# Two gated graph-update rounds over sorted edge lists with row layer normalisation

A Trainium2 kernel in raw Bass, and a series of changes to it. Each change is traced through the code, then its result is given.

The kernel handles edges in `NB` blocks of 512 and makes two rounds over them. GpSimd gathers source and destination rows, the tensor engine transposes them and forms the gate sums in PSUM, and the scalar and vector engines apply the gates. Round 1 keeps its new rows in `h1` and scatters them into `h_table`, while normalised rows of `x` pass through four `lnbuf` slots into `out`. Round 2 gathers from `h_table`, adds `xd` as a residual, normalises four tiles per block and scatters into `out`. Each engine has its own instruction stream, and counted semaphores order the sharing of the ring slots, including sharing between instructions of one engine.

## The inputs

The reference program's inputs, by name, type and shape:

~~~text
x: float32 [100000, 128]
src: int32 [25000]
dst: int32 [25000]
L0_gnn_W_msg: float32 [2, 256, 256]
L0_gnn_b_msg: float32 [2, 256]
L0_gnn_W_ih: float32 [2, 384, 256]
L0_gnn_W_hh: float32 [2, 384, 128]
L0_gnn_b_ih: float32 [2, 384]
L0_gnn_b_hh: float32 [2, 384]
~~~

## The kernel

This version passes the check below. Parts that the changes do not touch are left out, as marked.

~~~python
from contextlib import ExitStack
import concourse.bass as bass
from concourse import mybir
P = 128
TILES = 4
SLOTS = P * TILES
RING = 4
WIDE = 8
LAG = 5
SCT_LAG = 2
LN_ROWS = 16
ACT_ROWS = 14
SKIP = float(1 << 20)
EPS = 1e-5
F32 = mybir.dt.float32
BF16 = mybir.dt.bfloat16
F32R = mybir.dt.float32r
I32 = mybir.dt.int32
ALU = mybir.AluOpType
ACT = mybir.ActivationFunctionType
def build(nc, x, src, dst, W_msg, b_msg, W_ih, W_hh, b_ih, b_hh, out):
    N, H = x.shape
    E = src.shape[0]
    assert H == P and W_msg.shape[0] == 2
    NB = -(-E // SLOTS)
    NT = NB * TILES
    EP = NB * SLOTS
    LAST = NB - 1
    BODIES1 = LAST // RING
    BODIES = LAST // WIDE
    assert NB == BODIES1 * RING + 1 == BODIES * WIDE + 1
    HALF = BODIES1 // 2
    FIRST_B = HALF * RING
    assert HALF >= 2 and BODIES1 - HALF >= 3 and SCT_LAG <= RING
    LN_FULL = N // (P * LN_ROWS)
    LN_TAIL_P = (N - LN_FULL * P * LN_ROWS) // LN_ROWS
    assert LN_TAIL_P * LN_ROWS + LN_FULL * P * LN_ROWS == N and 0 < LN_TAIL_P < P
    assert LN_FULL == 2 * (LAST - FIRST_B) == LAST
    CHUNKS = 2 * FIRST_B
    COPY = N // (CHUNKS * 16) * 16
    COPY_REST = N - COPY * CHUNKS
    assert 0 < COPY_REST < COPY and COPY_REST % 16 == 0
    LN_STEPS = 14
    assert LN_STEPS < LN_ROWS
    GUESS = float(0x5f3759df - (1 << 30) - (1 << 22))
    PAIRS_UP_TO = 2 * (LAST - 2 - FIRST_B) + 1
    assert PAIRS_UP_TO == LAST - 3
    GATES = 4 * P
    ctx = ExitStack()
    with ctx:
        def sb(name, shape, dt=F32):
            return ctx.enter_context(nc.sbuf_tensor(name, shape, dt))
        def sem(name):
            return ctx.enter_context(nc.semaphore(name))
        def sems(name, n):
            return [sem(f"{name}{k}") for k in range(n)]
        dst_s = nc.dram_tensor("dst_s", [EP + 2], I32, kind="Internal").ap()
        src_s = nc.dram_tensor("src_s", [EP], I32, kind="Internal").ap()
        h_table = nc.dram_tensor("h_table", [N, P], F32, kind="Internal").ap()
        xd_spill = nc.dram_tensor("xd_spill", [NB, P, SLOTS], F32, kind="Internal").ap()
        rows_d = nc.dram_tensor("rows_d", [3, EP], BF16, kind="Internal").ap()
        deg_d = nc.dram_tensor("deg_d", [1, EP], F32, kind="Internal").ap()
# ... lines 63 to 76 left out
        WA = [sb("WA0", [P, 3 * P]), sb("WA1", [P, 3 * P], F32R)]
        WA_lo = sb("WA_lo", [P, 3 * P], F32R)
        WD = [sb(f"WD{t}", [P, 3 * P]) for t in range(2)]
        WH = [sb("WH0", [P, 3 * P]), sb("WH1", [P, 3 * P], F32R)]
        WH_lo = sb("WH_lo", [P, 3 * P], F32R)
        WB = [sb(f"WB{t}", [96, GATES], BF16) for t in range(2)]
# ... lines 83 to 87 left out
        psS = [ctx.enter_context(nc.psum_tensor(f"psS{k}", [P, SLOTS], F32)) for k in range(2)]
        psD = [ctx.enter_context(nc.psum_tensor(f"psD{k}", [P, SLOTS], F32)) for k in range(2)]
        psG = [ctx.enter_context(nc.psum_tensor(f"psG{k}", [P, 2, GATES], F32)) for k in range(2)]
        with ExitStack() as first:
            def sb_1(name, shape):
                return first.enter_context(nc.sbuf_tensor(name, shape, F32))
# ... lines 94 to 106 left out
        def over_h1(cols, dt=F32):
            a = h1[:, off[0]:off[0] + cols]
            off[0] += cols
            return a if dt is F32 else a.bitcast(dt)
# ... lines 111 to 203 left out
        block = ctx.enter_context(nc.Block())
        def known(b):
            return isinstance(b, int)
        def at_least(b, n):
            return not known(b) or b >= n
        def body(step, wide, i):
            for u in range(wide):
                step(i * wide + u, u, i)
        def bodies(eng, step, wide, first, n, peel_last=True):
            body(step, wide, first)
            with eng.Fori(first + 1, first + n - (1 if peel_last else 0)) as i:
                body(step, wide, i)
            if peel_last:
                body(step, wide, first + n - 1)
        def round_1(eng, step_a, step_b):
            bodies(eng, step_a, RING, 0, HALF, False)
            bodies(eng, step_b, RING, HALF, BODIES1 - HALF)
            step_b(LAST, 0, BODIES1)
        def round_2(eng, step):
            bodies(eng, step, WIDE, 0, BODIES)
            step(LAST, 0, BODIES)
        def uses(R, u, i):
            return i * (R.wide // RING) + u // RING
        def stream(b, u, i, g):
            q = (b - FIRST_B) * 2 + g
            return q, (2 * u + g) % 4, (i - HALF) * 2 + u // 2
        def wait_apart(eng, semaphore, value):
            eng.wait_ge(semaphore, value)
            eng.sem_inc(sp_steps if eng.engine == mybir.EngineType.SP else pool_steps, 1)
        def cols(b):
            return bass.ds(b * SLOTS, SLOTS)
        def ln_rows(ap, s):
            if known(s) and s == LN_FULL:
                return ap[LN_FULL * P * LN_ROWS:N, :].rearrange("(p r) f -> p r f", r=LN_ROWS)
            return ap[bass.ds(s * (P * LN_ROWS), P * LN_ROWS), :].rearrange("(p r) f -> p r f", r=LN_ROWS)
        def ln_p(s):
            return LN_TAIL_P if known(s) and s == LN_FULL else P
        @block.sync
        def _(sp):
# ... lines 243 to 247 left out
            sp.dma_start(dst_s[0:1].rearrange("(a n) -> a n", a=1), pad_idx[:, 0:1]).then_inc(lists_in, 16)
            sp.dma_start(dst_s[1 + E:EP + 2].rearrange("(a n) -> a n", a=1),
                         pad_idx[:, 0:EP + 1 - E]).then_inc(lists_in, 16)
            sp.dma_start(src_s[E:EP].rearrange("(a n) -> a n", a=1),
                         pad_idx[:, P:P + EP - E]).then_inc(lists_in, 16)
            sp.wait_ge(lists_in, 80)
            for k, (a, o) in enumerate(((dst_s, 1), (dst_s, 2), (src_s, 0), (dst_s, 0))):
                sp.dma_start(raw_idx[k][:, 0:P],
                             a[o:o + P * P].rearrange("(t p) -> t p", p=P)).then_inc(idx_in, 16)
                sp.dma_start(raw_idx[k][0:NT - P, P:2 * P],
                             a[o + P * P:o + NT * P].rearrange("(t p) -> t p", p=P)).then_inc(idx_in, 16)
            for t in range(2):
                sp.dma_start(wmsg_sb[t], W_msg[t].rearrange("(c m) f -> m c f", c=2)).then_inc(w_in, 16)
# ... lines 261 to 265 left out
                sp.dma_start(bih_rep[t][64:96, :],
                             b_ih[t].rearrange("(a n) -> a n", a=1).broadcast_to([32, 3 * P])).then_inc(w_in, 16)
                sp.dma_start(bhh_rep[t][64:96, :],
                             b_hh[t].rearrange("(a n) -> a n", a=1).broadcast_to([32, 3 * P])).then_inc(w_in, 16)
            sp.wait_ge(deg_ready, 1)
            for k, t in enumerate((b_same, b_hi, b_lo)):
                sp.dma_start(rows_d[k, 0:P * P].rearrange("(t p) -> t p", p=P), t[:, 0:P]).then_inc(deg_out, 16)
                sp.dma_start(rows_d[k, P * P:EP].rearrange("(t p) -> t p", p=P),
                             t[0:NT - P, P:2 * P]).then_inc(deg_out, 16)
            sp.dma_start(deg_d[0, 0:P * P].rearrange("(t p) -> t p", p=P), f_deg[:, 0:P]).then_inc(deg_out, 16)
            sp.dma_start(deg_d[0, P * P:EP].rearrange("(t p) -> t p", p=P),
                         f_deg[0:NT - P, P:2 * P]).then_inc(deg_out, 16)
            sp.wait_ge(deg_out, 8 * 16)
            def rows_load(R, b, u):
                k = u % RING
                if at_least(b, RING):
                    sp.wait_ge(R.gated, 2 * (b - RING) + 2)
                sp.dma_start(same[k][:, :], rows_d[0:1, cols(b)].broadcast_to([P, SLOTS]))\
                  .then_inc(R.rows_in[k], 16)
                for r in (1, 2):
                    sp.dma_start(degl[k][32 * (r - 1):32 * (r - 1) + 3, :],
                                 rows_d[r:r + 1, cols(b)].broadcast_to([3, SLOTS])).then_inc(R.rows_in[k], 16)
                if R is R2:
                    sp.dma_start(deg_rep[k][:, :], deg_d[:, cols(b)].broadcast_to([P, SLOTS])).then_inc(R.rows_in[k], 16)
            def copy_chunks(b):
                for g in range(2):
                    if at_least(b, 1):
                        wait_apart(sp, copied[g], b * 16)
                    sp.dma_start(h_table[bass.ds((b * 2 + g) * COPY, COPY), :].rearrange("(a r) f -> a (r f)", a=16),
                                 x[bass.ds((b * 2 + g) * COPY, COPY), :].rearrange("(a r) f -> a (r f)", a=16))\
                      .then_inc(copied[g], 16)
            def ln_load(s, k, before):
                if not known(before) or before > 0:
                    wait_apart(sp, ln_out[k], before * 16)
                sp.dma_start(lnbuf[k][0:ln_p(s)], ln_rows(x, s)).then_inc(ln_in[k], 16)
            def ln_store(s, k):
                sp.wait_ge(ln_done, s + 1)
                sp.wait_ge(ln_done_v, s + 1)
                sp.dma_start(ln_rows(out, s), lnbuf[k][0:ln_p(s)]).then_inc(ln_out[k], 16)
            def spill(b, u, i):
                sp.wait_ge(R1.dst_in[u % RING], (uses(R1, u, i) + 1) * 16 * TILES)
                sp.dma_start(xd_spill[bass.ds(b, 1)].rearrange("a p f -> (a p) f"),
                             dstbuf[u % RING][:, :]).then_inc(spilled[u % RING], 16)
            def step_a(b, u, i):
                rows_load(R1, b + 2, u + 2)
                spill(b, u, i)
                copy_chunks(b)
            def step_b(b, u, i):
                if not known(b) or b + 2 <= LAST:
                    rows_load(R1, b + 2, u + 2)
                spill(b, u, i)
                for g in range(2):
                    q, k, before = stream(b, u, i, g)
                    if at_least(b, FIRST_B + 1):
                        ln_store(q - 2, (k + 2) % 4)
                    if not known(q) or q + 2 <= LN_FULL:
                        ln_load(q + 2, (k + 2) % 4, before + (k >= 2))
            rows_load(R1, 0, 0)
            rows_load(R1, 1, 1)
            sp.dma_start(h_table[CHUNKS * COPY:N, :].rearrange("(a r) f -> a (r f)", a=16),
                         x[CHUNKS * COPY:N, :].rearrange("(a r) f -> a (r f)", a=16)).then_inc(rest_copied, 16)
            ln_load(0, 0, 0)
            ln_load(1, 1, 0)
            round_1(sp, step_a, step_b)
            sp.wait_ge(R1.updated, 2 * NB)
            for k in (1, 2):
                sp.wait_ge(ln_out[k], LN_FULL // 4 * 16)
            for u in range(RING):
                rows_load(R2, u, u)
            ln_store(LN_FULL, 0)
            for u in range(RING):
                sp.wait_ge(spilled[u], (BODIES1 + (u == 0)) * 16)
            sp.wait_ge(ln_out[3], LN_FULL // 4 * 16)
            def xd_load(b, u):
                k = u % RING
                if at_least(b, RING):
                    sp.wait_ge(y_done, 2 * (b - RING) + 2)
                sp.dma_start(xd[k][:, :, :],
                             xd_spill[bass.ds(b, 1)].rearrange("a p (t f) -> (a p) t f", t=TILES))\
                  .then_inc(xd_in[k], 16)
            def step_2(b, u, i):
                if at_least(b, RING):
                    rows_load(R2, b, u)
                xd_load(b, u)
            round_2(sp, step_2)
        @block.gpsimd
        def _(pool):
            nc.gpsimd.memset(pad_idx[:, 0:P], -1).then_inc(pad_set, 1)
            nc.gpsimd.memset(pad_idx[:, P:2 * P], 0).then_inc(pad_set, 1)
            nc.gpsimd.memset(ident[:, :], 0.0).then_inc(consts, 1)
            pool.wait_ge(consts, 1)
            nc.gpsimd.affine_select(out=ident[:, :], in_=ident[:, :], compare_op=ALU.not_equal, fill=1.0,
                                    base=0, pattern=[[-1, P]], channel_multiplier=1).then_inc(consts, 1)
            nc.gpsimd.memset(eps_col[:, :], EPS).then_inc(consts, 1)
            def gather(buf, table, idx, k, done):
                for t in range(TILES):
                    nc.gpsimd.indirect_dma_start(
                        out=buf[:, t * P:(t + 1) * P], out_offset=None, in_=table,
                        in_offset=bass.IndirectOffsetOnAxis(ap=idx[:, k * TILES + t:k * TILES + t + 1], axis=0),
                    ).then_inc(done, 16)
            def scatter(table, buf, idx, t0, done):
                for t in range(TILES):
                    nc.gpsimd.indirect_dma_start(
                        out=table, out_offset=bass.IndirectOffsetOnAxis(ap=idx[:, t:t + 1], axis=0),
                        in_=buf[:, (t0 + t) * P:(t0 + t + 1) * P], in_offset=None,
                        bounds_check=N - 1, oob_is_err=False,
                    ).then_inc(done, 16)
            def gather_src(b, u):
                wait_apart(pool, staged, b + 1)
                if at_least(b, RING):
                    wait_apart(pool, R1.turned, b - RING + 1)
                gather(srcbuf[u % RING], x, stage[u % RING], 0, R1.src_in[u % RING])
            def gather_dst(b, u, i):
                k = u % RING
                if at_least(b, RING):
                    wait_apart(pool, R1.updated, 2 * (b - RING) + 2)
                    wait_apart(pool, spilled[k], uses(R1, u, i) * 16)
                gather(dstbuf[k], x, stage[k], 1, R1.dst_in[k])
            def scatter_1(q, k):
                wait_apart(pool, sct_staged, q + 1)
                wait_apart(pool, h1_staged, q + 1)
                scatter(h_table, sctbuf[k], stage_out[k], 0, scattered[k])
            def step_a(b, u, i):
                gather_src(b, u)
                gather_dst(b, u, i)
            def step_b(b, u, i):
                if known(b) and b == FIRST_B + SCT_LAG:
                    for g in range(2):
                        pool.wait_ge(copied[g], FIRST_B * 16)
                    pool.wait_ge(rest_copied, 16)
                gather_src(b, u)
                q, k, _ = stream(b, u, i, 0)
                if at_least(b, FIRST_B + SCT_LAG):
                    scatter_1(q - 2 * SCT_LAG, (k - 2 * SCT_LAG) % 4)
                gather_dst(b, u, i)
                if at_least(b, FIRST_B + SCT_LAG):
                    scatter_1(q + 1 - 2 * SCT_LAG, (k + 1 - 2 * SCT_LAG) % 4)
            round_1(pool, step_a, step_b)
            for j in range(2 * (LAST - FIRST_B - SCT_LAG) + 2, NB):
                scatter_1(j, j % 4)
            for k in range(4):
                pool.wait_ge(scattered[k], (LAST // 4 + (k == 0)) * 16 * TILES)
            def gather_2(b, u):
                wait_apart(pool, staged2, b + 1)
                if at_least(b, RING):
                    wait_apart(pool, R2.turned, b - RING + 1)
                gather(srcbuf[u % RING], h_table, stage[u % RING], 0, R2.src_in[u % RING])
            def scatter_2(b, u):
                wait_apart(pool, out_staged, b + 1)
                wait_apart(pool, f_done, b + 1)
                scatter(out, y[u][:, :, :].rearrange("p r f -> p (r f)"), stage_out[u], 0, final_out[u])
            def step_2(b, u, i):
                gather_2(b, u)
                if known(b) and b == LAG:
                    for k in range(4):
                        pool.wait_ge(ln_out[k], (LN_FULL // 4 + (k == 0)) * 16)
                if at_least(b, LAG):
                    scatter_2(b - LAG, (u - LAG) % WIDE)
            round_2(pool, step_2)
            for b in range(LAST - LAG + 1, LAST + 1):
                scatter_2(b, b % WIDE)
            for u in range(WIDE):
                pool.wait_ge(final_out[u], (BODIES + (u == 0)) * 16 * TILES)
        @block.tensor
        def _(pe):
            pe.wait_ge(consts, 2)
            pe.wait_ge(idx_f, 1)
            for k, f in enumerate((f_idx[2], f_node, f_out)):
                for c in range(2):
                    last = nc.tensor.transpose(psG[k % 2][:, k // 2, c * P:(c + 1) * P], f[:, c * P:(c + 1) * P],
                                               ident[:, :])
            last.then_inc(idx_t, 1)
# ... lines 438 to 452 left out
            for t in range(2):
# ... lines 454 to 457 left out
                for g in range(3):
                    last = nc.tensor.transpose(psG[t][:, 0, g * P:(g + 1) * P], whh_sb[t][:, g, :], ident[:, :])
            last.then_inc(w_t, 1)
            pe.wait_ge(w_tc, 1)
            pe.wait_ge(bm_ready, 1)
            for t in range(2):
# ... lines 464 to 486 left out
            def gates(R, w, b, u, i, groups=(0, 1)):
# ... lines 488 to 494 left out
                for g in groups:
# ... lines 496 to 498 left out
                    for t in range(2):
                        c = slice((2 * g + t) * P, (2 * g + t + 1) * P)
                        G = psG[g][:, t, :]
                        nc.tensor.matmul(G, degl[u % RING][:, c], WB[w][:, :], start=True, stop=False)
                        nc.tensor.matmul(G[:, 0:3 * P], dhT[v][:, c], WD[w][:, :], start=False, stop=False)
                        if R is R1:
                            nc.tensor.matmul(G[:, 0:3 * P], aT[v][:, c], WA[w][:, :], start=False, stop=False)
                            last = nc.tensor.matmul(G[:, P:4 * P], hT[v][:, c], WH[w][:, :], start=False, stop=True)
                        else:
                            h_hi = hT_hi[v]
                            nc.tensor.matmul(G[:, 0:3 * P], aT_hi[v][:, c], WA[w][:, :], start=False, stop=False)
                            nc.tensor.matmul(G[:, 0:3 * P], aT_hi[v][:, c], WA_lo[:, :], start=False, stop=False)
                            nc.tensor.matmul(G[:, 0:3 * P], aT_lo[v][:, c], WA[w][:, :], start=False, stop=False)
                            nc.tensor.matmul(G[:, P:4 * P], h_hi[:, c], WH[w][:, :], start=False, stop=False)
                            nc.tensor.matmul(G[:, P:4 * P], h_hi[:, c], WH_lo[:, :], start=False, stop=False)
                            last = nc.tensor.matmul(G[:, P:4 * P], hT_lo[v][:, c], WH[w][:, :], start=False, stop=True)
                    last.then_inc(R.gated, 1)
            def turn_next(R, b, u, i, dst_n):
                if not known(b) or b < LAST:
                    turn(R, b + 1, (u + 1) % R.wide, i + (u == R.wide - 1), dst_n)
            def step_a(b, u, i):
                turn_next(R1, b, u, i, 16 * TILES)
                gates(R1, 0, b, u, i)
            def step_b(b, u, i):
                gates(R1, 0, b, u, i, (0,))
                turn_next(R1, b, u, i, 16 * TILES)
                gates(R1, 0, b, u, i, (1,))
            turn(R1, 0, 0, 0, 16 * TILES)
            round_1(pe, step_a, step_b)
            def step_2(b, u, i):
                turn_next(R2, b, u, i, 1)
                gates(R2, 1, b, u, i)
            turn(R2, 0, 0, 0, 1)
            round_2(pe, step_2)
        @block.scalar
        def _(act):
            act.wait_ge(w_t, 1)
            for t in range(2):
                nc.scalar.activation(wihT[t][:, 0, :], psS[t][:, 0:3 * P], ACT.Copy)
                nc.scalar.activation(wihT[t][:, 1, :], psD[t][:, 0:3 * P], ACT.Copy)
                last = nc.scalar.activation(WH[t][:, :], psG[t][:, 0, 0:3 * P], ACT.Copy)
            last.then_inc(w_tc, 1)
            def evac(R, b, u):
                act.wait_ge(R.turned, b + 1)
                if at_least(b, 2):
                    act.wait_ge(R.gated, 2 * (b - 1))
                to = (hT if R is R1 else hT_hi)[u % 2]
                nc.scalar.activation(to[:, :], psD[u % 2][:, :], ACT.Copy).then_inc(R.hT_ready, 1)
            def a_high(b, u):
                act.wait_ge(R2.scan_a, b + 1)
                nc.scalar.activation(aT_hi[u % 2][:, :], aT[u % 2][:, :], ACT.Copy).then_inc(a_hi_ready, 1)
            def sigmoids(R, b, g):
                q = 2 * b + g
                act.wait_ge(R.gated, q + 1)
                if at_least(b, 1):
                    act.wait_ge(R.zd_done, q - 1)
                nc.scalar.activation(rz[g][:, :, :], psG[g][:, :, P:3 * P], ACT.Sigmoid).then_inc(R.rz_ready, 1)
            def tanhs(R, b, g):
                act.wait_ge(R.npre_done, 2 * b + g + 1)
                nc.scalar.activation(nn[g][:, :, :], npre[g][:, :, :], ACT.Tanh).then_inc(R.tanh_done, 1)
            def ln_apply(s, k, rows):
                act.wait_ge(ln_coef, s + 1)
                n, v = ln_p(s), k % 2
                for r in rows:
                    last = nc.scalar.activation(lnbuf[k][0:n, r, :], lnbuf[k][0:n, r, :], ACT.Identity,
                                                bias=small[v][0:n, 7, r:r + 1], scale=small[v][0:n, 6, r:r + 1])
                last.then_inc(ln_done, 1)
            def stage_h1(q, k, before):
                act.wait_ge(R1.updated, 2 * q + 2)
                if at_least(q, 4):
                    act.wait_ge(scattered[k], before * 16 * TILES)
                nc.scalar.activation(sctbuf[k][:, :], h1[:, cols(q)], ACT.Copy).then_inc(h1_staged, 1)
            def step_a(b, u, i):
                if at_least(b, 1):
                    tanhs(R1, b - 1, 1)
                evac(R1, b + 1, u + 1)
                sigmoids(R1, b, 0)
                tanhs(R1, b, 0)
                sigmoids(R1, b, 1)
            def step_b(b, u, i):
                for g in range(2):
                    q, k, before = stream(b, u, i, g)
                    if g == 0:
                        tanhs(R1, b - 1, 1)
                    else:
                        tanhs(R1, b, 0)
                        if not known(b) or b < LAST:
                            evac(R1, b + 1, u + 1)
                    if not known(q) or q <= PAIRS_UP_TO:
                        stage_h1(q, k, before)
                    elif g == 1:
                        stage_h1(b - 1, (b - 1) % 4, (b - 1) // 4)
                    sigmoids(R1, b, g)
                    if at_least(q, 1) and (not known(q) or q < LN_FULL):
                        ln_apply(q - 1, (k - 1) % 4, range(ACT_ROWS))
            evac(R1, 0, 0)
            round_1(act, step_a, step_b)
            tanhs(R1, LAST, 1)
            stage_h1(LAST, 0, LAST // 4)
            def load_h(b, u):
                if at_least(b, RING):
                    act.wait_ge(R2.updated, 2 * (b - RING) + 2)
                nc.scalar.activation(dstbuf[u % RING][:, :], h1[:, cols(b)], ACT.Copy)\
                  .then_inc(R2.dst_in[u % RING], 1)
            def f_sqrt(b, v):
                act.wait_ge(f_w, b + 1)
                nc.scalar.activation(small[v][:, 4, 0:TILES], small[v][:, 3, 0:TILES], ACT.Sqrt,
                                     bias=eps_col[:, :], scale=0.25).then_inc(f_sd, 1)
            def f_apply(b, u, tiles):
                act.wait_ge(f_coef, b + 1)
                v = u % 2
                for t in tiles:
                    last = nc.scalar.activation(y[u][:, t, :], y[u][:, t, :], ACT.Identity,
                                                bias=small[v][:, 7, t:t + 1], scale=small[v][:, 5, t:t + 1])
                if tiles[-1] == TILES - 1:
                    last.then_inc(f_done, 1)
            for u in range(RING):
                act.wait_ge(spilled[u], (BODIES1 + (u == 0)) * 16)
            for u in range(RING):
                load_h(u, u)
            for s in (LN_FULL - 1, LN_FULL):
                ln_apply(s, s % 4, range(ACT_ROWS))
            act.wait_ge(R1.gated, 2 * NB)
            evac(R2, 0, 0)
            for k in range(4):
                act.wait_ge(scattered[k], (LAST // 4 + (k == 0)) * 16 * TILES)
            a_high(0, 0)
            def step_2(b, u, i):
                if not known(b) or b < LAST:
                    evac(R2, b + 1, u + 1)
                if at_least(b, 1):
                    tanhs(R2, b - 1, 1)
                sigmoids(R2, b, 0)
                if at_least(b, 3):
                    f_apply(b - 3, (u - 3) % WIDE, (2, 3))
                if not known(b) or b < LAST:
                    a_high(b + 1, u + 1)
                if at_least(b, 2):
                    f_sqrt(b - 2, (u - 2) % 2)
                sigmoids(R2, b, 1)
                tanhs(R2, b, 0)
                if not known(b) or b + RING - 1 <= LAST and b >= 1:
                    load_h(b + RING - 1, u + RING - 1)
                if at_least(b, 2):
                    f_apply(b - 2, (u - 2) % WIDE, (0, 1))
            round_2(act, step_2)
            tanhs(R2, LAST, 1)
            f_apply(LAST - 2, (LAST - 2) % WIDE, (2, 3))
            for b in (LAST - 1, LAST):
                f_sqrt(b, b % 2)
                f_apply(b, b % WIDE, range(TILES))
        @block.vector
        def _(dve):
            links = [0]
            def link(ins):
                links[0] += 1
                ins.then_inc(prep_v, 1)
                dve.wait_ge(prep_v, links[0])
            for k in range(RING):
                nc.vector.memset(degl[k][0:64, :], 0.0)
# ... lines 659 to 669 left out
            for k in range(4):
                nc.vector.tensor_copy(f_idx[k][:, 0:P], raw_idx[k][:, 0:P])
                last = nc.vector.tensor_copy(f_idx[k][0:NT - P, P:2 * P], raw_idx[k][0:NT - P, P:2 * P])
            link(last)
            link(nc.vector.tensor_tensor(f_same, f_idx[0], f_idx[1], ALU.is_equal))
# ... lines 675 to 683 left out
            for k in range(3):
                last = nc.vector.tensor_copy(
                    idx_all[:, :, k, :], psG[k % 2][:, k // 2, 0:NT].rearrange("p (b t) -> p b t", t=TILES))
            link(last)
            def stage_idx(b, u, ready, scat=False):
                d, a = (stage_out, slice(2, 3)) if scat else (stage, slice(0, 2))
                nc.vector.tensor_copy(d[u][:, :].rearrange("p (b k t) -> p b k t", b=1, t=TILES),
                                      idx_all[:, bass.ds(b, 1), a, :]).then_inc(ready, 1)
# ... lines 692 to 713 left out
            link(nc.vector.tensor_copy(b_hi, f_deg))
            nc.vector.tensor_tensor(b_lo, f_deg, b_hi, ALU.subtract).then_inc(deg_ready, 1)
            dve.wait_ge(w_in, 2 * 7 * 16)
            for t in range(2):
                for c in range(2):
                    last = nc.vector.tensor_copy(bm_rep[t][:, c, :], bm_col[t][:, c:c + 1].broadcast_to([P, 96]))
            last.then_inc(bm_ready, 1)
            dve.wait_ge(w_tc, 1)
            dve.wait_ge(idx_ready, 1)
            dve.wait_ge(w_c, 1)
# ... lines 724 to 751 left out
            def scan_src(R, b, u, i):
                v = u % 2
                dve.wait_ge(R.rows_in[u % RING], (uses(R, u, i) + 1) * (48 if R is R1 else 64))
                dve.wait_ge(R.turned, b + 1)
                if at_least(b, 2):
                    dve.wait_ge(R.gated, 2 * (b - 1))
                if at_least(b, 1):
                    dve.wait_ge(R.scan_a, b)
                nc.vector.tensor_tensor_scan(aT[v][:, :], same[u % RING][:, :], psS[v][:, :],
                                             aT[1 - v][:, SLOTS - 1:SLOTS], ALU.mult, ALU.add).then_inc(R.scan_a, 1)
            def scan_dst(R, b, u):
                v = u % 2
                dve.wait_ge(R.hT_ready, b + 1)
                if R is R1:
                    if at_least(b, 1):
                        dve.wait_ge(R.scanned, b)
                    nc.vector.tensor_tensor_scan(dhT[v][:, :], same[u % RING][:, :], psD[v][:, :],
                                                 dhT[1 - v][:, SLOTS - 1:SLOTS], ALU.mult, ALU.add)\
                      .then_inc(R.scanned, 1)
                else:
                    nc.vector.tensor_tensor(dhT[v][:, :], deg_rep[u % RING][:, :], psD[v][:, :], ALU.mult)\
                      .then_inc(R.scanned, 1)
            def h_low(b, u):
                v = u % 2
                dve.wait_ge(R2.hT_ready, b + 1)
                nc.vector.tensor_tensor(hT_lo[v][:, :], psD[v][:, :], hT_hi[v][:, :].bitcast(F32),
                                        ALU.subtract)
            def a_low(b, u):
                v = u % 2
                dve.wait_ge(a_hi_ready, b + 1)
                nc.vector.tensor_tensor(aT_lo[v][:, :], aT[v][:, :], aT_hi[v][:, :].bitcast(F32), ALU.subtract)\
                  .then_inc(a_lo_ready, 1)
            def gate_hn(R, b, g):
                dve.wait_ge(R.rz_ready, 2 * b + g + 1)
                nc.vector.tensor_tensor(npre[g][:, :, :], rz[g][:, :, 0:P], psG[g][:, :, 3 * P:4 * P],
                                        ALU.mult).then_inc(R.rh_done, 1)
            def add_inn(R, b, g):
                dve.wait_ge(R.rh_done, 2 * b + g + 1)
                nc.vector.tensor_tensor(npre[g][:, :, :], npre[g][:, :, :], psG[g][:, :, 0:P],
                                        ALU.add).then_inc(R.npre_done, 1)
            def candidate(R, b, g):
                gate_hn(R, b, g)
                add_inn(R, b, g)
            def h_minus_n(R, b, u, g):
                h = dstbuf[u % RING][:, g * 2 * P:(g + 1) * 2 * P].rearrange("p (t f) -> p t f", t=2)
                dve.wait_ge(R.tanh_done, 2 * b + g + 1)
                nc.vector.tensor_tensor(dd[g][:, :, :], h, nn[g][:, :, :], ALU.subtract).then_inc(R.diff_done, 1)
            def times_z(R, b, g):
                dve.wait_ge(R.diff_done, 2 * b + g + 1)
                nc.vector.tensor_tensor(dd[g][:, :, :], rz[g][:, :, P:2 * P], dd[g][:, :, :], ALU.mult)\
                  .then_inc(R.zd_done, 1)
            def plus_n(R, b, g, to):
                dve.wait_ge(R.zd_done, 2 * b + g + 1)
                nc.vector.tensor_tensor(to, nn[g][:, :, :], dd[g][:, :, :], ALU.add).then_inc(R.updated, 1)
            def update(R, b, u, g, to, between=None):
                h_minus_n(R, b, u, g)
                if between:
                    between()
                times_z(R, b, g)
                plus_n(R, b, g, to)
            def h1_group(b, g):
                return h1[:, bass.ds(b * SLOTS + g * 2 * P, 2 * P)].rearrange("p (t f) -> p t f", t=2)
            def ln_chain_step(s, k, c):
                n, S, T = ln_p(s), small[k % 2], st[k % 2]
                row = [S[0:n, j, :] for j in range(8)]
                if c == 0:
                    dve.wait_ge(ln_bn, s + 1)
                    if at_least(s, 2):
                        dve.wait_ge(ln_done, s - 1)
                    nc.vector.tensor_tensor(row[0], T[0:n, :, 1], T[0:n, :, 4], ALU.add)
                    nc.vector.tensor_tensor(row[1], T[0:n, :, 1], T[0:n, :, 4], ALU.subtract)
# ... lines 823 to 846 left out
            def ln_apply(s, k):
                n, v = ln_p(s), k % 2
                dve.wait_ge(ln_coef, s + 1)
                for r in range(ACT_ROWS, LN_ROWS):
                    last = nc.vector.tensor_scalar(lnbuf[k][0:n, r, :], lnbuf[k][0:n, r, :],
                                                   small[v][0:n, 6, r:r + 1], small[v][0:n, 7, r:r + 1],
                                                   ALU.mult, ALU.add)
                last.then_inc(ln_done_v, 1)
# ... lines 855 to 864 left out
            def next_indices(b, u, i):
                dve.wait_ge(R1.src_in[u % RING], (uses(R1, u, i) + 1) * 16 * TILES)
                dve.wait_ge(R1.dst_in[u % RING], (uses(R1, u, i) + 1) * 16 * TILES)
                stage_idx(b + RING, u % RING, staged)
            def sct_indices(q, k, before):
                if at_least(q, 4):
                    dve.wait_ge(scattered[k], before * 16 * TILES)
                stage_idx(q, k, sct_staged, scat=True)
            def step_a(b, u, i):
                next_indices(b, u, i)
                scan_src(R1, b + 1, (u + 1) % RING, i + (u == RING - 1))
                if at_least(b, 1):
                    update(R1, b - 1, u - 1, 1, h1_group(b - 1, 1))
                candidate(R1, b, 0)
                scan_dst(R1, b + 1, u + 1)
                update(R1, b, u, 0, h1_group(b, 0))
                candidate(R1, b, 1)
            def step_b(b, u, i):
# ... lines 883 to 885 left out
                for g in range(2):
# ... lines 887 to 889 left out
                    elif g == 1:
                        sct_indices(b - 1, (b - 1) % 4, (b - 1) // 4)
                    streams = not known(q) or q < LN_FULL
                    if streams:
                        ln_stats(q, k, before, range(LN_STEPS))
                    if more and g == 1:
                        scan_src(R1, b + 1, (u + 1) % RING, i + (u == RING - 1))
                        scan_dst(R1, b + 1, u + 1)
# ... lines 898 to 902 left out
                    candidate(R1, b, g)
                    if streams and at_least(q, 1):
                        ln_apply(q - 1, (k - 1) % 4)
            dve.wait_ge(w_ready, 1)
# ... lines 907 to 911 left out
            for u in range(RING):
                stage_idx(u, u, staged2)
            ln_stats(LN_FULL, 0, LN_FULL // 4, range(LN_ROWS))
            ln_apply(LN_FULL - 1, (LN_FULL - 1) % 4)
            for c in range(LN_STEPS):
                ln_chain_step(LN_FULL, 0, c)
            ln_apply(LN_FULL, 0)
            dve.wait_ge(R1.scanned, NB)
            for k in range(2):
                last = nc.vector.memset(aT[k][:, SLOTS - 1:SLOTS], 0.0)
            link(last)
            for u in range(RING):
                dve.wait_ge(scattered[u], (LAST // 4 + (u == 0)) * 16 * TILES)
            dve.wait_ge(ln_out[1], LN_FULL // 4 * 16)
            def residual(b, u, i, g):
                k = u % RING
                if known(b) and b == 0 and g == 0:
                    for j in (0, 3):
                        dve.wait_ge(ln_out[j], (LN_FULL // 4 + (j == 0)) * 16)
                if g == 0:
                    dve.wait_ge(xd_in[k], uses(R2, u, i) * 16 + 16)
                    if not known(i) or i > 0:
                        dve.wait_ge(final_out[u], i * 16 * TILES)
                dve.wait_ge(R2.updated, 2 * b + g + 1)
                nc.vector.tensor_tensor(y[u][:, 2 * g:2 * g + 2, :], hout[g][:, :, :], xd[k][:, 2 * g:2 * g + 2, :],
                                        ALU.add)\
                  .then_inc(y_done, 1)
            def y_stats(b, u, g):
                dve.wait_ge(y_done, 2 * b + g + 1)
                for t in (2 * g, 2 * g + 1):
                    last = nc.vector.bn_stats(st[u % 2][:, t, :], y[u][:, t, :])
                if g == 1:
                    last.then_inc(f_bn, 1)
            def moments_1(b, v):
                S, T = small[v][:, :, 0:TILES], st[v][:, 0:TILES, :]
                dve.wait_ge(f_bn, b + 1)
                if at_least(b, 2):
                    dve.wait_ge(f_done, b - 1)
                nc.vector.tensor_tensor(S[:, 0, :], T[:, :, 1], T[:, :, 4], ALU.add)
                nc.vector.tensor_tensor(S[:, 1, :], T[:, :, 1], T[:, :, 4], ALU.subtract)
                nc.vector.tensor_tensor(S[:, 2, :], T[:, :, 2], T[:, :, 5], ALU.add).then_inc(f_sum, 1)
            def moments_2(b, v):
                S = small[v][:, :, 0:TILES]
                dve.wait_ge(f_sum, 2 * b + 1)
                nc.vector.tensor_tensor(S[:, 1, :], S[:, 1, :], S[:, 1, :], ALU.mult).then_inc(f_sum, 1)
            def moments_3(b, v):
                S = small[v][:, :, 0:TILES]
                dve.wait_ge(f_sum, 2 * b + 2)
                nc.vector.scalar_tensor_tensor(out=S[:, 3, :], in0=S[:, 2, :], scalar=4.0 / P, in1=S[:, 1, :],
                                               op0=ALU.mult, op1=ALU.add).then_inc(f_w, 1)
            def finish_1(b, v):
                dve.wait_ge(f_sd, b + 1)
                nc.vector.reciprocal(small[v][:, 5, 0:TILES], small[v][:, 4, 0:TILES]).then_inc(f_rs, 1)
            def finish_2(b, v):
                S = small[v][:, :, 0:TILES]
                dve.wait_ge(f_rs, b + 1)
                nc.vector.scalar_tensor_tensor(out=S[:, 7, :], in0=S[:, 0, :], scalar=-0.5, in1=S[:, 5, :],
                                               op0=ALU.mult, op1=ALU.mult).then_inc(f_coef, 1)
            def step_2(b, u, i):
                more = not known(b) or b < LAST
                prev = at_least(b, 1)
                pu, pi = (u - 1) % WIDE, i - (u == 0)
                if not known(b) or b + RING <= LAST:
                    dve.wait_ge(R2.src_in[u % RING], (uses(R2, u, i) + 1) * 16 * TILES)
                    stage_idx(b + RING, u % RING, staged2)
                if not known(i) or i > 0:
                    dve.wait_ge(final_out[u], i * 16 * TILES)
                stage_idx(b, u, out_staged, scat=True)
                if more:
                    scan_src(R2, b + 1, u + 1 if u + 1 < WIDE else 0, i + (u + 1 == WIDE))
                if prev:
                    h_minus_n(R2, b - 1, pu, 1)
                gate_hn(R2, b, 0)
                if prev:
                    times_z(R2, b - 1, 1)
                if more:
                    h_low(b + 1, u + 1)
                add_inn(R2, b, 0)
                if more:
                    scan_dst(R2, b + 1, u + 1)
                if prev:
                    plus_n(R2, b - 1, 1, hout[1][:, :, :])
                if more:
                    a_low(b + 1, u + 1)
                if prev:
                    residual(b - 1, pu, pi, 1)
                if at_least(b, 2):
                    finish_1(b - 2, u % 2)
                if prev:
                    y_stats(b - 1, pu, 1)
                gate_hn(R2, b, 1)
                if at_least(b, 2):
                    finish_2(b - 2, u % 2)
                h_minus_n(R2, b, u, 0)
                add_inn(R2, b, 1)
                if prev:
                    moments_1(b - 1, pu % 2)
                times_z(R2, b, 0)
                if prev:
                    moments_2(b - 1, pu % 2)
                plus_n(R2, b, 0, hout[0][:, :, :])
                if prev:
                    moments_3(b - 1, pu % 2)
                residual(b, u, i, 0)
                y_stats(b, u, 0)
            scan_src(R2, 0, 0, 0)
            h_low(0, 0)
            scan_dst(R2, 0, 0)
            a_low(0, 0)
            round_2(dve, step_2)
            update(R2, LAST, 0, 1, hout[1][:, :, :])
            residual(LAST, 0, BODIES, 1)
            y_stats(LAST, 0, 1)
            moments_1(LAST, 0)
            moments_2(LAST, 0)
            moments_3(LAST, 0)
            for b in (LAST - 1, LAST):
                finish_1(b, b % 2)
                finish_2(b, b % 2)
_INS = ["x", "src", "dst", "L0_gnn_W_msg", "L0_gnn_b_msg", "L0_gnn_W_ih", "L0_gnn_W_hh", "L0_gnn_b_ih", "L0_gnn_b_hh"]
def kernel(**inputs):
# ... lines 1033 to 1038 left out
    for name in _INS:
        a = np.ascontiguousarray(inputs[name])
        arrays[f"in_{name}"] = a
        args.append(nc.dram_tensor(f"in_{name}", a.shape, mb.dt.from_np(a.dtype), kind="ExternalInput").ap())
    out = nc.dram_tensor("out_rows", arrays["in_x"].shape, mb.dt.float32, kind="ExternalOutput").ap()
# ... lines 1044 to 1047 left out
~~~

## The check

Each version is built for the chip and then run in the instruction-level simulator with its race detector on. The run must end, and the outputs must be finite and agree with the reference within bounds. A version can fail by a data race (a PSUM bank conflict among them), a semaphore race, a deadlock, NaN or inf, wrong values, a read of memory that it has not written, or a refusal by the build. The simulator fills memory that was never written with NaN and refuses most reads of bytes that still belong to an earlier tile.

## Change 1, to the kernel above

~~~diff
--- before.py
+++ after.py
@@ -327,15 +327,12 @@
             ln_load(0, 0, 0)
             ln_load(1, 1, 0)
             round_1(sp, step_a, step_b)
-            sp.wait_ge(R1.updated, 2 * NB)
-            for k in (1, 2):
-                sp.wait_ge(ln_out[k], LN_FULL // 4 * 16)
-            for u in range(RING):
-                rows_load(R2, u, u)
             ln_store(LN_FULL, 0)
             for u in range(RING):
                 sp.wait_ge(spilled[u], (BODIES1 + (u == 0)) * 16)
-            sp.wait_ge(ln_out[3], LN_FULL // 4 * 16)
+            for k in range(4):
+                sp.wait_ge(ln_out[k], (LN_FULL // 4 + (k == 0)) * 16)
+            sp.wait_ge(R1.updated, 2 * NB)
             def xd_load(b, u):
                 k = u % RING
                 if at_least(b, RING):
@@ -344,8 +341,7 @@
                              xd_spill[bass.ds(b, 1)].rearrange("a p (t f) -> (a p) t f", t=TILES))\
                   .then_inc(xd_in[k], 16)
             def step_2(b, u, i):
-                if at_least(b, RING):
-                    rows_load(R2, b, u)
+                rows_load(R2, b, u)
                 xd_load(b, u)
             round_2(sp, step_2)
         @block.gpsimd
@@ -414,11 +410,10 @@
                 wait_apart(pool, out_staged, b + 1)
                 wait_apart(pool, f_done, b + 1)
                 scatter(out, y[u][:, :, :].rearrange("p r f -> p (r f)"), stage_out[u], 0, final_out[u])
+            for k in range(4):
+                pool.wait_ge(ln_out[k], (LN_FULL // 4 + (k == 0)) * 16)
             def step_2(b, u, i):
                 gather_2(b, u)
-                if known(b) and b == LAG:
-                    for k in range(4):
-                        pool.wait_ge(ln_out[k], (LN_FULL // 4 + (k == 0)) * 16)
                 if at_least(b, LAG):
                     scatter_2(b - LAG, (u - LAG) % WIDE)
             round_2(pool, step_2)
@@ -551,7 +546,7 @@
                 q = 2 * b + g
                 act.wait_ge(R.gated, q + 1)
                 if at_least(b, 1):
-                    act.wait_ge(R.zd_done, q - 1)
+                    act.wait_ge(R.updated, q - 1)
                 nc.scalar.activation(rz[g][:, :, :], psG[g][:, :, P:3 * P], ACT.Sigmoid).then_inc(R.rz_ready, 1)
             def tanhs(R, b, g):
                 act.wait_ge(R.npre_done, 2 * b + g + 1)
@@ -629,21 +624,20 @@
                 if at_least(b, 1):
                     tanhs(R2, b - 1, 1)
                 sigmoids(R2, b, 0)
-                if at_least(b, 3):
-                    f_apply(b - 3, (u - 3) % WIDE, (2, 3))
                 if not known(b) or b < LAST:
                     a_high(b + 1, u + 1)
                 if at_least(b, 2):
                     f_sqrt(b - 2, (u - 2) % 2)
+                tanhs(R2, b, 0)
+                if at_least(b, 2):
+                    f_apply(b - 2, (u - 2) % WIDE, (0, 1))
                 sigmoids(R2, b, 1)
-                tanhs(R2, b, 0)
                 if not known(b) or b + RING - 1 <= LAST and b >= 1:
                     load_h(b + RING - 1, u + RING - 1)
                 if at_least(b, 2):
-                    f_apply(b - 2, (u - 2) % WIDE, (0, 1))
+                    f_apply(b - 2, (u - 2) % WIDE, (2, 3))
             round_2(act, step_2)
             tanhs(R2, LAST, 1)
-            f_apply(LAST - 2, (LAST - 2) % WIDE, (2, 3))
             for b in (LAST - 1, LAST):
                 f_sqrt(b, b % 2)
                 f_apply(b, b % WIDE, range(TILES))
@@ -922,12 +916,11 @@
             link(last)
             for u in range(RING):
                 dve.wait_ge(scattered[u], (LAST // 4 + (u == 0)) * 16 * TILES)
-            dve.wait_ge(ln_out[1], LN_FULL // 4 * 16)
+            dve.wait_ge(ln_done, LN_FULL + 1)
+            for k in range(4):
+                dve.wait_ge(ln_out[k], (LN_FULL // 4 + (k == 0)) * 16)
             def residual(b, u, i, g):
                 k = u % RING
-                if known(b) and b == 0 and g == 0:
-                    for j in (0, 3):
-                        dve.wait_ge(ln_out[j], (LN_FULL // 4 + (j == 0)) * 16)
                 if g == 0:
                     dve.wait_ge(xd_in[k], uses(R2, u, i) * 16 + 16)
                     if not known(i) or i > 0:
@@ -982,37 +975,37 @@
                 if prev:
                     h_minus_n(R2, b - 1, pu, 1)
                 gate_hn(R2, b, 0)
-                if prev:
-                    times_z(R2, b - 1, 1)
                 if more:
                     h_low(b + 1, u + 1)
                 add_inn(R2, b, 0)
                 if more:
                     scan_dst(R2, b + 1, u + 1)
                 if prev:
-                    plus_n(R2, b - 1, 1, hout[1][:, :, :])
+                    times_z(R2, b - 1, 1)
                 if more:
                     a_low(b + 1, u + 1)
                 if prev:
-                    residual(b - 1, pu, pi, 1)
+                    plus_n(R2, b - 1, 1, hout[1][:, :, :])
                 if at_least(b, 2):
                     finish_1(b - 2, u % 2)
                 if prev:
-                    y_stats(b - 1, pu, 1)
-                gate_hn(R2, b, 1)
+                    residual(b - 1, pu, pi, 1)
                 if at_least(b, 2):
                     finish_2(b - 2, u % 2)
                 h_minus_n(R2, b, u, 0)
+                if prev:
+                    y_stats(b - 1, pu, 1)
+                times_z(R2, b, 0)
+                if prev:
+                    moments_1(b - 1, pu % 2)
+                plus_n(R2, b, 0, hout[0][:, :, :])
+                if prev:
+                    moments_2(b - 1, pu % 2)
+                gate_hn(R2, b, 1)
+                residual(b, u, i, 0)
                 add_inn(R2, b, 1)
                 if prev:
-                    moments_1(b - 1, pu % 2)
-                times_z(R2, b, 0)
-                if prev:
-                    moments_2(b - 1, pu % 2)
-                plus_n(R2, b, 0, hout[0][:, :, :])
-                if prev:
                     moments_3(b - 1, pu % 2)
-                residual(b, u, i, 0)
                 y_stats(b, u, 0)
             scan_src(R2, 0, 0, 0)
             h_low(0, 0)
~~~

The change moves the second round's first `rows_load` calls and the `ln_out` waits, makes `sigmoids` wait on `updated`, and reorders `step_2` on the scalar and vector engines. Two things are to be checked: whether the new orders of `step_2` let every wait between the two engines be met, and whether each second-round write to `same`, `degl`, `deg_rep` and `xd` follows the last earlier access to its bytes.

In block b the scalar engine runs `evac`, `tanhs(R2, b - 1, 1)`, `sigmoids(R2, b, 0)`, `a_high`, `f_sqrt`, `tanhs(R2, b, 0)`, half of `f_apply`, then `sigmoids(R2, b, 1)`, which waits for `updated` 2b. The vector engine gives 2b in `plus_n(R2, b - 1, 1, ...)`. Up to there it needs `tanh_done` 2b, `rz_ready` 2b+1, `hT_ready` b+2 and `a_hi_ready` b+2, all raised by the first four calls. `finish_1` follows `f_sqrt`, and `finish_2` gives the `f_coef` that `f_apply` awaits. `gate_hn(R2, b, 1)`, which needs `sigmoids(R2, b, 1)`, stands later, so no circle closes. In round 1, `update` puts `plus_n` straight behind `times_z`, with no scalar wait between.

Before `round_2` the sync engine waits for every `ln_out` and `spilled` total and for `R1.updated` 2 * NB. That count lies behind the last round-1 gates, which consume `degl` and both scans of `same`. From block 4 on, `rows_load` waits for `R2.gated` 2(b-4)+2, and `xd_load` for `y_done` 2(b-4)+2, given by the slot's last `residual`. Each load follows its slot's last reader.

Verdict: it passes the check.

Result: the version passed the check.

## Change 2, on top of change 1

~~~diff
--- before.py
+++ after.py
@@ -330,9 +330,7 @@
             ln_store(LN_FULL, 0)
             for u in range(RING):
                 sp.wait_ge(spilled[u], (BODIES1 + (u == 0)) * 16)
-            for k in range(4):
-                sp.wait_ge(ln_out[k], (LN_FULL // 4 + (k == 0)) * 16)
-            sp.wait_ge(R1.updated, 2 * NB)
+            sp.wait_ge(ln_out[3], LN_FULL // 4 * 16)
             def xd_load(b, u):
                 k = u % RING
                 if at_least(b, RING):
@@ -599,14 +597,13 @@
                 act.wait_ge(f_w, b + 1)
                 nc.scalar.activation(small[v][:, 4, 0:TILES], small[v][:, 3, 0:TILES], ACT.Sqrt,
                                      bias=eps_col[:, :], scale=0.25).then_inc(f_sd, 1)
-            def f_apply(b, u, tiles):
+            def f_apply(b, u):
                 act.wait_ge(f_coef, b + 1)
                 v = u % 2
-                for t in tiles:
+                for t in range(TILES):
                     last = nc.scalar.activation(y[u][:, t, :], y[u][:, t, :], ACT.Identity,
                                                 bias=small[v][:, 7, t:t + 1], scale=small[v][:, 5, t:t + 1])
-                if tiles[-1] == TILES - 1:
-                    last.then_inc(f_done, 1)
+                last.then_inc(f_done, 1)
             for u in range(RING):
                 act.wait_ge(spilled[u], (BODIES1 + (u == 0)) * 16)
             for u in range(RING):
@@ -628,19 +625,17 @@
                     a_high(b + 1, u + 1)
                 if at_least(b, 2):
                     f_sqrt(b - 2, (u - 2) % 2)
+                sigmoids(R2, b, 1)
                 tanhs(R2, b, 0)
-                if at_least(b, 2):
-                    f_apply(b - 2, (u - 2) % WIDE, (0, 1))
-                sigmoids(R2, b, 1)
                 if not known(b) or b + RING - 1 <= LAST and b >= 1:
                     load_h(b + RING - 1, u + RING - 1)
                 if at_least(b, 2):
-                    f_apply(b - 2, (u - 2) % WIDE, (2, 3))
+                    f_apply(b - 2, (u - 2) % WIDE)
             round_2(act, step_2)
             tanhs(R2, LAST, 1)
             for b in (LAST - 1, LAST):
                 f_sqrt(b, b % 2)
-                f_apply(b, b % WIDE, range(TILES))
+                f_apply(b, b % WIDE)
         @block.vector
         def _(dve):
             links = [0]
@@ -986,26 +981,26 @@
                     a_low(b + 1, u + 1)
                 if prev:
                     plus_n(R2, b - 1, 1, hout[1][:, :, :])
+                if prev:
+                    residual(b - 1, pu, pi, 1)
                 if at_least(b, 2):
                     finish_1(b - 2, u % 2)
                 if prev:
-                    residual(b - 1, pu, pi, 1)
+                    y_stats(b - 1, pu, 1)
+                gate_hn(R2, b, 1)
                 if at_least(b, 2):
                     finish_2(b - 2, u % 2)
                 h_minus_n(R2, b, u, 0)
+                add_inn(R2, b, 1)
                 if prev:
-                    y_stats(b - 1, pu, 1)
+                    moments_1(b - 1, pu % 2)
                 times_z(R2, b, 0)
                 if prev:
-                    moments_1(b - 1, pu % 2)
+                    moments_2(b - 1, pu % 2)
                 plus_n(R2, b, 0, hout[0][:, :, :])
                 if prev:
-                    moments_2(b - 1, pu % 2)
-                gate_hn(R2, b, 1)
+                    moments_3(b - 1, pu % 2)
                 residual(b, u, i, 0)
-                add_inn(R2, b, 1)
-                if prev:
-                    moments_3(b - 1, pu % 2)
                 y_stats(b, u, 0)
             scan_src(R2, 0, 0, 0)
             h_low(0, 0)
~~~

The change reduces the sync engine's waits on `ln_out` and `R1.updated` before `round_2` to one on `ln_out[3]`, makes `f_apply` one call per block, and reorders `step_2`. Two things are to be checked: whether the remaining waits order second-round loads after the last accesses to the bytes they overwrite, including stores from `lnbuf`, and whether the waits between `step_2` on the scalar and vector engines can be met.

`ln_store(LN_FULL, 0)` waits for `ln_done` `LN_FULL + 1`. The scalar engine gives that after `stage_h1(LAST, 0, LAST // 4)`, which waits for `R1.updated` 2 * LAST + 2, equal to 2 * NB, so round 1's reads of `same` and `degl` are over. `ln_out[3]` at `LN_FULL // 4 * 16` includes tile LN_FULL - 1, stored after the last tiles of `lnbuf[1]` and `lnbuf[2]`. These stores span 128 partitions, hence 16 engines, and the Trainium skill's page "DMA: Bandwidth & Descriptors" has each increment land after all earlier writes of its engine. For `lnbuf[0]`, the printed kernel issues its first `rows_load(R2, u, u)` before the tail store and `xd_load` without a wait on it, so neither overlaps that slot.

The scalar engine's `sigmoids(R2, b, 1)` needs `updated` 2b from `plus_n(R2, b - 1, 1, ...)`, up to which the vector engine's waits on the scalar engine are met by `evac`, `tanhs(R2, b - 1, 1)`, `sigmoids(R2, b, 0)` and `a_high`, all earlier. `finish_1` needs only `f_sqrt`, also earlier. `gate_hn(R2, b, 1)` and `finish_2` precede `h_minus_n(R2, b, u, 0)`, so `f_apply` gets `f_coef` b-1, and `moments_1` needs `f_done` from block b-1. Every wait is met.

Verdict: it passes the check.

Result: the version passed the check.

## Change 3, on top of change 2

~~~diff
--- before.py
+++ after.py
@@ -330,7 +330,9 @@
             ln_store(LN_FULL, 0)
             for u in range(RING):
                 sp.wait_ge(spilled[u], (BODIES1 + (u == 0)) * 16)
-            sp.wait_ge(ln_out[3], LN_FULL // 4 * 16)
+            for k in range(4):
+                sp.wait_ge(ln_out[k], (LN_FULL // 4 + (k == 0)) * 16)
+            sp.wait_ge(R1.updated, 2 * NB)
             def xd_load(b, u):
                 k = u % RING
                 if at_least(b, RING):
@@ -990,6 +992,8 @@
                 gate_hn(R2, b, 1)
                 if at_least(b, 2):
                     finish_2(b - 2, u % 2)
+                if prev:
+                    y_stats(b - 1, pu, 1)
                 h_minus_n(R2, b, u, 0)
                 add_inn(R2, b, 1)
                 if prev:
~~~

The change makes the sync engine wait on all four `ln_out` semaphores and on `R1.updated` before `round_2`, and adds a `y_stats(b - 1, pu, 1)` call after `finish_2` in the vector engine's `step_2`. Two things are to be checked: whether the sync engine's waits can be met before any second-round load is issued, and whether `moments_1`'s wait on `f_bn` covers every write to the `st` entries it reads.

Tiles 0 to `LN_FULL` are stored round-robin over four slots, and `LN_FULL` is a multiple of 8. The `ln_out` totals are therefore `LN_FULL // 4 * 16`, with 16 more on slot 0, and all these stores precede the waits. `R1.updated` 2 * NB is already implied: `stage_h1(LAST, 0, LAST // 4)` waits for it ahead of the last `ln_done`. The sync engine's waits are met.

In block 1, `y_stats(b - 1, pu, 1)` now runs twice. The first call writes entries 2 and 3 of `st[0]`; only entry 3's `bn_stats` raises `f_bn`. Then come `gate_hn(R2, b, 1)` and the second call, which waits for `y_done` 2. `residual` raised that before the first call, so it covers none of its writes. The Trainium skill's page "VectorE: DVE Perf Modes" says the pipeline drain is no data-visibility fence.

The second write of entry 2 is unordered against the first, a race on `st[0]`. Equal bytes make that overlap harmless on a chip. Later, `f_bn` gains two per block, so `moments_1`'s wait for n+1 is met by earlier blocks' 2n.

Verdict: it fails with a data race.

Result: the version failed with a data race.

~~~text
RaceCondition: Single-core race (core 0)
WRITE(st0) without proper synchronization with prior op WRITE(st0) which is DVE instruction #2574, but this WRITE is only synchronized with DVE instructions through #2573.
Prior Instruction I-9987 : DVE BNStats wait:S[y_done]>=2 out=[dt.float32@st0_set+12:[[96, 128], [1, 6]]] in=[dt.float32@y0_set+256:[[512, 128], [1, 128]]] 
Current Instruction I-9992 : DVE BNStats wait:S[y_done]>=2 out=[dt.float32@st0_set+12:[[96, 128], [1, 6]]] in=[dt.float32@y0_set+256:[[512, 128], [1, 128]]] 
~~~

## Change 4, on top of change 2

~~~diff
--- before.py
+++ after.py
@@ -330,7 +330,9 @@
             ln_store(LN_FULL, 0)
             for u in range(RING):
                 sp.wait_ge(spilled[u], (BODIES1 + (u == 0)) * 16)
-            sp.wait_ge(ln_out[3], LN_FULL // 4 * 16)
+            for k in range(4):
+                sp.wait_ge(ln_out[k], (LN_FULL // 4 + (k == 0)) * 16)
+            sp.wait_ge(R1.updated, 2 * NB)
             def xd_load(b, u):
                 k = u % RING
                 if at_least(b, RING):
@@ -408,10 +410,11 @@
                 wait_apart(pool, out_staged, b + 1)
                 wait_apart(pool, f_done, b + 1)
                 scatter(out, y[u][:, :, :].rearrange("p r f -> p (r f)"), stage_out[u], 0, final_out[u])
-            for k in range(4):
-                pool.wait_ge(ln_out[k], (LN_FULL // 4 + (k == 0)) * 16)
             def step_2(b, u, i):
                 gather_2(b, u)
+                if known(b) and b == LAG:
+                    for k in range(4):
+                        pool.wait_ge(ln_out[k], (LN_FULL // 4 + (k == 0)) * 16)
                 if at_least(b, LAG):
                     scatter_2(b - LAG, (u - LAG) % WIDE)
             round_2(pool, step_2)
~~~

The change makes the sync engine wait on all four `ln_out` semaphores and on `R1.updated` before `round_2`, and moves the gpsimd engine's `ln_out` waits into `step_2` at `b == LAG`. Two things are to be checked: whether every `scatter_2` into `out` follows the `ln_store` writes there, and whether the sync engine's waits order the second-round loads after the last accesses to the bytes they overwrite.

`out` receives `LN_FULL + 1` stores, tile s on `ln_out[s % 4]`, each worth 16. `LN_FULL` is a multiple of 8, so the totals are `LN_FULL // 4 * 16`, plus 16 on slot 0, exactly what GpSimd waits for. `LAG` is 5 and `WIDE` is 8, so block 5 falls in the first unrolled body, where `known(b)` holds and the waits are emitted once. `scatter_2` first runs there, on block 0, directly behind those waits. Blocks 0 to 4 only call `gather_2`, which reads `h_table`. Later scatters, in the loop and after it, follow in the same instruction stream. The sync engine issues every store before its own `round_2`, so the waits are met.

On the sync engine the same four totals stand before `round_2`, so no store is still reading `lnbuf` when a second-round load is issued. `R1.updated` 2 * NB comes from the last `plus_n`, behind the gates that use `degl` and the scans of `same`. The `spilled` totals cover every write of `xd_spill`. After block 3, `rows_load` waits on `R2.gated` and `xd_load` on `y_done` for the block four earlier.

Verdict: it passes the check.

Result: the version passed the check.
